# A change to a kernel

A Trainium2 kernel in raw Bass. Each change is traced through the code before it is run; then its result is given, and at the end why.

## The inputs

From the reference program:

~~~python
kernel_name = 'mk_dlrm_tower_d1_rec_r8_b570c2'
~~~

The reference program's inputs, by name, type and shape:

~~~text
dense_ctx: float32 [1024, 16]
ids: int32 [1024, 40]
tbl_0: float32 [125000, 16]
tbl_1: float32 [125000, 16]
tbl_2: float32 [1000, 16]
tbl_3: float32 [125000, 16]
tbl_4: float32 [1250, 16]
tbl_5: float32 [125000, 16]
tbl_6: float32 [125000, 16]
tbl_7: float32 [12500, 16]
tbl_8: float32 [1000, 16]
tbl_9: float32 [12500, 16]
tbl_10: float32 [12500, 16]
tbl_11: float32 [1000, 16]
tbl_12: float32 [125000, 16]
tbl_13: float32 [12500, 16]
tbl_14: float32 [125000, 16]
tbl_15: float32 [125000, 16]
tbl_16: float32 [125000, 16]
tbl_17: float32 [1250, 16]
tbl_18: float32 [1250, 16]
tbl_19: float32 [1000, 16]
tbl_20: float32 [125000, 16]
tbl_21: float32 [1250, 16]
tbl_22: float32 [1000, 16]
tbl_23: float32 [1250, 16]
tbl_24: float32 [1250, 16]
tbl_25: float32 [125000, 16]
tbl_26: float32 [12500, 16]
tbl_27: float32 [12500, 16]
tbl_28: float32 [1250, 16]
tbl_29: float32 [125000, 16]
tbl_30: float32 [125000, 16]
tbl_31: float32 [125000, 16]
tbl_32: float32 [1000, 16]
tbl_33: float32 [1250, 16]
tbl_34: float32 [12500, 16]
tbl_35: float32 [1000, 16]
tbl_36: float32 [1000, 16]
tbl_37: float32 [1000, 16]
tbl_38: float32 [1000, 16]
tbl_39: float32 [1000, 16]
W_top1: float32 [400, 512]
b_top1: float32 [512]
W_top2: float32 [512, 256]
b_top2: float32 [256]
W_top3: float32 [256, 1]
L0_rec_k0: float32 [128, 40, 40]
L0_rec_k1: float32 [128, 128, 40]
L0_rec_k2: float32 [128, 128, 40]
~~~

## The kernel

This version passes the check below. Parts that the changes do not touch are left out, as marked.

~~~python
from contextlib import ExitStack
import concourse.bass as bass
from concourse import mybir
F32 = mybir.dt.float32
F32R = mybir.dt.float32r
I32 = mybir.dt.int32
ALU = mybir.AluOpType
ACT = mybir.ActivationFunctionType
AX = mybir.AxisListType
P = 128
M, D = 40, 16
BATCH = 1024
QC = 512
QB = QC // D
QUADS = BATCH // QB
BB = P // D
JB = QC // P
BLOCKS = QUADS * JB
TB = P // BB
PARTIES = [*((first, 2 * TB) for first in range(0, BLOCKS - 2 * TB, 2 * TB)),
           (BLOCKS - 2 * TB, TB), (BLOCKS - TB, TB)]
ENDS = [first + size for first, size in PARTIES]
PARTY = max(size for first, size in PARTIES)
PARTY_OF_BLOCK = [i for i, (first, size) in enumerate(PARTIES) for k in range(size)]
MC = QC // P
CHUNKS = M // MC
M1 = M + 1
UNITS = [(0, 0, QC // 2), (0, QC // 2, QC // 2), *((n, 0, QC) for n in range(1, QUADS))]
UNIT_OF_BLOCK = [v for v, (n, at, cols) in enumerate(UNITS) for j in range(cols // P)]
UNIT_OF_QUAD = [1, *range(2, QUADS + 1)]
PACK = P // QB
EACH = M // PACK
HALF_PACK, HALF_EACH = 2 * PACK, EACH // 2
TURNS = 3
GP = TURNS * M
GROUPS = (M // 2 + 1) // TURNS
FIRST = GROUPS
ROWS = M + M // 2
HALF_ROWS = M + M // 2 + M // 10
PAIRS = ((0, 2), (2, 4), (4, 6), (6, 7))
HALF_PARTS = (0, 2, 4, 7)
NA = [5] * BLOCKS
NA[2:10:2] = [4] * 4
NA[BLOCKS - 2:] = [6, 7]
ND = [CHUNKS - n for n in NA]
YA, YD = 2, 3
RING = 8
A_LIST = [(b, a) for b in range(BLOCKS) for a in range(NA[b])]
V_LIST = [(b, c) for b in range(BLOCKS) for c in range(ND[b])]
A_AT = {chunk: i for i, chunk in enumerate(A_LIST)}
V_AT = {chunk: i for i, chunk in enumerate(V_LIST)}
SUMS_BEFORE = [sum(max(n - 1, 0) for n in NA[:b]) for b in range(BLOCKS + 1)]
AHEAD = [CHUNKS - n for n in ND]
# ... lines 54 to 56 left out
LATE_SUMS = 5
# ... lines 58 to 76 left out
SLOTS = slots()
_times = [b + a / NA[b] for b, a in A_LIST] + [BLOCKS]
GATHERS_AT = [min((QUADS - 2) * EACH, 3 + int(_t * EACH / JB) + min(int(_t / 2), EACH - 3)) for _t in _times]
FRONT = {"first": (-24,), "pair": (-20, -13, -6, 2), "layer1": (1, 3, 5, 7, 8, 10, 11), "scalars": (17,),
# ... lines 81 to 86 left out
FRONT_OF_HALF = {"first": ((0, 5),), "pair": ((0, 6), (0, 7), (0, 8), (0, 9)),
# ... lines 88 to 92 left out
FRONTS = {2: FRONT_OF_2, 3: FRONT_OF_3, 4: FRONT_OF_4}
GB = 2
GRAMS = BLOCKS // GB
HALF = P // 2
HB = BB // 2
TURNED_AT = GB * HB * M1
MERGE_AT, MERGE_LATE_AT = 1, 4
GRAM_PLACES = [(GB * n + 3, 7) for n in range(GRAMS - 1)]
GRAM_PLACES[0:2] = (4, 6), (6, 9)
GRAM_AT = {at: n for n, at in enumerate(GRAM_PLACES)}
L3_FROM, L3_PARTS = 29, 14
Z_AFTER = L3_FROM + L3_PARTS
def chunks_after(b, u):
    ended = sum(end <= b for end in ENDS[:-1])
    return ended - 1, (b - ENDS[ended - 1] + 1) * CHUNKS + u if ended else -1
def place(name, i, v):
    if v <= 2:
        return (FRONT_OF_HALF, FRONT_OF_1)[v - 1][name][i]
    n = v - 1
    return divmod((n - 1) * JB * CHUNKS + FRONTS.get(n, FRONT)[name][i], CHUNKS)
STEPS_AT = {}
for _name in FRONT:
    for _v in range(1, len(UNITS)):
        for _i in range(len(FRONT[_name])):
            STEPS_AT.setdefault(place(_name, _i, _v), []).append((_name, _i, _v))
def grams_before(at):
    return sum(gram < at for gram in GRAM_PLACES)
def front_steps(b, u):
    return STEPS_AT.get((b, u), ())
def cin_tower(nc, e_rows, e_half, dense_t, ids, base, table, w1, b1, w2, b2, w3, k0_first, k0_second, k1_t, k2_t, out):
    B = BATCH
    H1, H2 = w1.shape[1], w2.shape[1]
    F1, F2 = H1 // P, H2 // P
    DC = dense_t.shape[0]
    with ExitStack() as ctx:
        def sb(name, shape, dt=F32):
            return ctx.enter_context(nc.sbuf_tensor(name, shape, dt))
        def shared(name, shape):
            with nc.sbuf_tensor(name, shape, F32) as tensor:
                pass
            return tensor, sb(name + "_late", shape, F32R)
        def sem(name):
            return ctx.enter_context(nc.semaphore(name))
        ids_all = sb("ids_all", [P, QUADS, EACH], I32)
        base_sb = sb("base_sb", [P, 2, EACH], I32)
        e = [sb(f"e{i}", [P, EACH * D]) for i in range(3)]
        rotated_even = sb("rotated0", [P, GROUPS + 1, QC])
        rotated_odd, rotated_late = shared("rotated1", [P, GROUPS + 1, QC])
        rotated = [rotated_even, rotated_odd]
        k0s = sb("k0s", [GP, GROUPS, P])
        x1h = [sb(f"x1h{i}", [P, QC], F32R) for i in range(2)]
        x1l = [sb(f"x1l{i}", [P, QC], F32R) for i in range(2)]
        ec = [sb(f"ec{i}", [P, JB, M]) for i in range(4)]
        k1h = sb("k1h", [P, M * P], F32R)
        k1l = sb("k1l", [P, M * P], F32R)
        k2, k2_late = shared("k2", [P, M * P])
        scaled = sb("scaled", [P, RING, QC])
        k0b = scaled[0:GP, 0:2, :].rearrange("p a b -> p (a b)")[:, 0:GROUPS * P]\
            .rearrange("p (g o) -> p g o", g=GROUPS)
        partial = sb("partial", [P, 2, 2 * MC, P])
        acc = partial[:, :, 0:MC, :]
        sums = partial[:, :, MC:2 * MC, :].rearrange("p a k o -> p a (k o)")
        x2 = [sb(f"x2{i}", [P, P]) for i in range(2 * GB)]
        mask = sb("mask", [P, BB])
        ebd = [sb(f"ebd{i}", [P, JB, BB, M1]) for i in range(2)]
        G_all, G_late = shared("G", [P, M1 * PARTY * BB])
        k1_raw = G_all[:, 0:M * P]
        def G_of(i):
            size = PARTIES[i][1] * BB
            return G_all[:, 0:M1 * size].rearrange("p (m b) -> p m b", b=size)
        ident = sb("ident", [P, P])
        z = [sb(f"z{i}", [P, B]) for i in range(3)]
        late = rotated[0][:].rearrange("p g c -> p (g c)")
        w1z = late[:, 0:3 * H1].rearrange("p (k n) -> p k n", k=3)
        w2s = late[:, 3 * H1:3 * H1 + F1 * H2].rearrange("p (k n) -> p k n", k=F1)
        context = late[:, 3 * H1 + F1 * H2:4 * H1 + F1 * H2 + B]
        w1d, dense = context[:, 0:H1], context[:, H1:H1 + B]
        CONTEXT_ROWS = [slice(32 * k, 32 * k + DC) for k in range(3)]
        w1z_flat, w2_flat = late[:, 0:3 * H1], late[:, 3 * H1:3 * H1 + F1 * H2]
        w3s = sb("w3s", [P, F2])
        b1s = sb("b1s", [P, F1])
        b2s = sb("b2s", [P, F2])
        rows_late = rotated_late[:].rearrange("p g c -> p (g c)")
        G_half = G_late[:, M1 * TB * BB:2 * M1 * TB * BB]
        def pieces(buffer, first, count):
            return [buffer[:, k * QC:(k + 1) * QC] for k in range(first, first + count)]
        w1z_hi, w1z_lo = rows_late[:, 0:3 * H1], rows_late[:, 3 * H1:6 * H1]
        relu = [*pieces(rotated_odd[:].rearrange("p g c -> p (g c)"), 6, 2),
                *pieces(G_all[:, M1 * TB * BB:2 * M1 * TB * BB], 9, 1)]
        context_split = G_half[:, 6 * QC:9 * QC]
        w1d_split, dense_split = context_split[:, 0:H1], context_split[:, H1:H1 + B]
        w2_hi, w2_lo = k1h[:, 0:F1 * H2], k1h[:, 2 * QC:2 * QC + F1 * H2]
        w3_hi, w3_lo = k1h[:, 4 * QC:4 * QC + F2], k1h[:, 4 * QC + F2:4 * QC + 2 * F2]
        z_hi = [pieces(G_half, 0, 3), pieces(k1h, 5, 3)]
        z_lo = [pieces(G_half, 3, 3), [*pieces(k1h, 8, 2), *pieces(k1l, 0, 1)]]
        h_hi = {(half, 0): pieces(k1l, 1, F1) for half in range(2)}
        h_lo = {(half, 0): [*pieces(k1l, 1 + F1 + F2, 3), x1h[0][:]] for half in range(2)}
        h_hi[0, 1], h_lo[0, 1] = pieces(k1l, 1 + F1, F2), [x1l[0][:], x1h[1][:]]
        h_hi[1, 1], h_lo[1, 1] = pieces(k2_late, 0, F2), pieces(k2_late, F2, F2)
        hidden = (F1, F2, 1)
        JOBS = [(half, layer, f) for half, layer in ((0, 0), (0, 1), (1, 0), (1, 1), (0, 2), (1, 2))
                for f in range(hidden[layer])]
        PARTS = [job for job in JOBS if job[1] < 2]
        JOBS_FIRST, JOBS_NEXT = F1 - 1, F1
        y = partial[0:1, 0, :, :].rearrange("p k o -> p (k o)")
        def bank(name):
            return ctx.enter_context(nc.psum_tensor(name, [P, QC], F32))
# ... lines 200 to 203 left out
        mlp_banks = [f_ps, *y_act, *y_dve]
        ids_in, k0_in, k2_in, late_in = sem("ids_in"), sem("k0_in"), sem("k2_in"), sem("late_in")
        ids_first_in = sem("ids_first_in")
        k1_in = [sem(f"k1_in{part}") for part in range(CHUNKS // 2)]
# ... lines 208 to 214 left out
        pool_const, ids_ready, sum_step = sem("pool_const"), sem("ids_ready"), sem("sum_step")
        context_cleared = sem("context_cleared")
        scalars_turned, l1_step, ya_ready, yd_ready = (
            sem("scalars_turned"), sem("l1_step"), sem("ya_ready"), sem("yd_ready"))
        g_done, z3_done, mlp_done = sem("g_done"), sem("z3_done"), sem("mlp_done")
        k1h_ready, k1_copied, first_copied, ec_ready, x1h_ready = (
            sem("k1h_ready"), sem("k1_copied"), sem("first_copied"), sem("ec_ready"), sem("x1h_ready"))
        scaled_ready, g_out, z_out, mlp_out, split_high = (
            sem("scaled_ready"), sem("g_out"), sem("z_out"), sem("mlp_out"), sem("split_high"))
# ... lines 224 to 228 left out
        STORES, LOADS = 2, TURNS
        def lane(v, lanes):
            return lanes if v == 0 else UNITS[v][0] % lanes
        def gathered_count(v):
            n = UNITS[v][0]
            if v == 0:
                return 16 * HALF_EACH
            return 16 * (HALF_EACH if n % 3 == 0 else EACH) + 16 * EACH * (n // 3)
        def stored_count(v):
            return 16 * STORES * (1 if v == 0 else UNITS[v][0] // 2 + 1)
        def loaded_count(v):
            return 16 * LOADS * (1 if v == 0 else UNITS[v][0] // 2 + 1)
        def placed_count(n):
            return 16 * BB * (n // 2 + 1)
        def sums_count(b):
            return SUMS_BEFORE[b + 1]
        def used_count(i):
            b, a = A_LIST[i]
            return SUMS_BEFORE[b] + max(a, 1)
        def seeded_count(b):
            return MC * (V_AT[b, 0] + 1)
        def block_count(b):
            return MC * (V_AT[b, ND[b] - 1] + 1)
        LATE = 11 * 16
        K1_PARTS = CHUNKS // 2
        def e_rows_of(v):
            n, at, cols = UNITS[v]
            if v < 2:
                return e_half[v * HALF_ROWS:(v + 1) * HALF_ROWS, :]
            return e_rows[n * ROWS:(n + 1) * ROWS, :]
        def load_rows(engine, v, first_group, end_group, landed):
            n, at, cols = UNITS[v]
            for a in range(TURNS):
                dst = rotated[n % 2][a * M:(a + 1) * M, first_group:end_group, at:at + cols]
                rows = e_rows_of(v)
                row = 0 if first_group == FIRST else TURNS * first_group + a
                rows = rows[row:row + M, :]
                (down, _), (across, _) = rows.ap
                src = bass.AP(tensor=rows.tensor, offset=rows.offset,
                              ap=[[down, M], [TURNS * down, end_group - first_group], [across, cols]])
                engine.dma_start(dst, src).then_inc(landed, 16)
        block = ctx.enter_context(nc.Block())
        @block.sync
        def _(sp):
            def store(v):
                n, at, cols = UNITS[v]
                sp.wait_ge(gathered[lane(v, 3)], gathered_count(v))
                pack, each = (HALF_PACK, HALF_EACH) if v < 2 else (PACK, EACH)
                rows = e_rows_of(v)
                (down, _), (across, _) = rows.ap
                for again in range(STORES):
                    row = again * M
                    fields = -(-M // 2 // pack) if again else each
                    first = HALF_EACH if v == 1 else 0
                    dst = bass.AP(tensor=rows.tensor, offset=rows.offset + row * down,
                                  ap=[[D * across, P], [pack * down, fields], [across, D]])
                    src = e[n % 3][:, first * D:(first + fields) * D]
                    sp.dma_start(dst, src.rearrange("p (g d) -> p g d", d=D)).then_inc(stored[lane(v, 2)], 16)
            def load(v):
                n, at, cols = UNITS[v]
                sp.wait_ge(stored[lane(v, 2)], stored_count(v))
                if n >= 2:
                    sp.wait_ge(l1_step, GROUPS * (UNIT_OF_QUAD[n - 2] + 1))
                if v == 0:
                    for first, end, landed in zip(HALF_PARTS, HALF_PARTS[1:], half_in):
                        load_rows(sp, v, first, end, landed)
                else:
                    load_rows(sp, v, FIRST, FIRST + 1, first_in[lane(v, 2)])
                    load_rows(sp, v, 0, GROUPS, groups_in[lane(v, 2)])
            def place_diagonal(n):
                sp.wait_ge(ec_ready, UNIT_OF_QUAD[n] + 1)
                if n >= 2:
                    sp.wait_ge(g_done, JB // GB * (n - 1))
                for b in range(BB):
                    rows = slice(b * D, (b + 1) * D)
                    sp.dma_start(ebd[n % 2][rows, :, b, 0:M], ec[n % 4][rows, :, :]).then_inc(placed[n % 2], 16)
            ids_of = ids.rearrange("p (n g) -> p n g", g=EACH)
            sp.dma_start(ids_all[:, 0:1, :], ids_of[:, 0:1, :]).then_inc(ids_first_in, 16)
            sp.dma_start(base_sb[:], base.rearrange("p (k g) -> p k g", g=EACH)).then_inc(ids_first_in, 16)
            for part in range(K1_PARTS):
                cols = slice(part * 2 * QC, (part + 1) * 2 * QC)
                sp.dma_start(k1_raw[:, cols], k1_t[:, cols]).then_inc(k1_in[part], 16)
            sp.dma_start(k0s[:], k0_first).then_inc(k0_in, 16)
            sp.dma_start(k0b[:], k0_second).then_inc(k0_in, 16)
            sp.dma_start(ids_all[:, 1:QUADS, :], ids_of[:, 1:QUADS, :]).then_inc(ids_in, 16)
            store(0)
            load(0)
            store(1)
            load(1)
            store(2)
            load(2)
            sp.wait_ge(ebd_cleared, 1)
            place_diagonal(0)
            store(UNIT_OF_QUAD[2])
            load(UNIT_OF_QUAD[2])
            for n in range(QUADS):
                if n + 3 < QUADS:
                    store(UNIT_OF_QUAD[n + 3])
                    load(UNIT_OF_QUAD[n + 3])
                if n + 1 < QUADS:
                    place_diagonal(n + 1)
                if n == 1:
                    sp.dma_start(k2[:], k2_t).then_inc(k2_in, 16)
                    sp.dma_start(w3s[:], w3).then_inc(late_in, 16)
                    sp.dma_start(b1s[:], b1).then_inc(late_in, 16)
                    sp.dma_start(b2s[:], b2).then_inc(late_in, 16)
            sp.wait_ge(l1_step, GROUPS * (len(UNITS) - 1))
            sp.dma_start(w1z, w1[0:3 * P, :].rearrange("(k p) n -> p k n", p=P)).then_inc(late_in, 16)
            sp.dma_start(w2s, w2.rearrange("(k p) n -> p k n", p=P)).then_inc(late_in, 16)
            sp.wait_ge(context_cleared, 1)
            for rows in CONTEXT_ROWS:
                sp.dma_start(w1d[rows, :], w1[3 * P:3 * P + DC, :]).then_inc(late_in, 16)
                sp.dma_start(dense[rows, :], dense_t).then_inc(late_in, 16)
            sp.wait_ge(mlp_out, len(JOBS))
            sp.dma_start(out, y).then_inc(out_done, 16)
            sp.wait_ge(out_done, 16)
        SPLITS = [*((z[i][:, 0:QC], z_hi[0][i], z_lo[0][i]) for i in range(3)), (w1z_flat, w1z_hi, w1z_lo),
                  (w1d, w1d_split, None), (dense, dense_split, None), (w2_flat, w2_hi, w2_lo), (w3s[:], w3_hi, w3_lo),
                  *((z[i][:, QC:2 * QC], z_hi[1][i], z_lo[1][i]) for i in range(3))]
        SPLIT_W1, SPLIT_CONTEXT, SPLIT_W2, SPLIT_W3, SPLIT_Z = 4, 6, 7, 8, 9
        SPLITS_AT = {(BLOCKS - 7, 4): 0, (BLOCKS - 7, 7): 1, (BLOCKS - 6, 4): 2, (BLOCKS - 4, 4): 3, (BLOCKS - 4, 8): 4,
                     (BLOCKS - 3, 4): 5}
        @block.gpsimd
        def _(pool):
            def gather(n, g):
                if n >= 3 and g == 0:
                    pool.wait_ge(stored[(n - 3) % 2], stored_count(UNIT_OF_QUAD[n - 3]))
                pool.indirect_dma_start(e[n % 3][:, g * D:(g + 1) * D], None, table,
                                        bass.IndirectOffsetOnAxis(ap=ids_all[:, n, g:g + 1], axis=0))\
                    .then_inc(gathered[3 if n == 0 and g < HALF_EACH else n % 3], 16)
            nc.gpsimd.memset(mask[:], 1.0).then_inc(pool_const, 1)
            nc.gpsimd.memset(ident[:], 0.0).then_inc(pool_const, 1)
            pool.wait_ge(pool_const, 2)
            nc.gpsimd.affine_select(out=ident[:], in_=ident[:], compare_op=ALU.not_equal, fill=1.0, base=0,
                                    pattern=[[-1, P]], channel_multiplier=1).then_inc(pool_const, 1)
            nc.gpsimd.affine_select(out=mask[:], in_=mask[:], compare_op=ALU.is_ge, fill=0.0, base=0,
                                    pattern=[[-D, BB]], channel_multiplier=1).then_inc(pool_const, 1)
            pool.wait_ge(pool_const, 4)
            nc.gpsimd.affine_select(out=mask[:], in_=mask[:], compare_op=ALU.is_ge, fill=0.0, base=D - 1,
                                    pattern=[[D, BB]], channel_multiplier=-1).then_inc(pool_const, 1)
            pool.wait_ge(ids_first_in, 32)
            nc.gpsimd.tensor_tensor(ids_all[:, 0, :], ids_all[:, 0, :], base_sb[:, 0, :], ALU.add).then_inc(ids_ready, 1)
            pool.wait_ge(ids_ready, 1)
            for g in range(EACH):
                gather(0, g)
            pool.wait_ge(ids_in, 16)
            nc.gpsimd.tensor_tensor(ids_all[:, 1:QUADS, :], ids_all[:, 1:QUADS, :], base_sb[:, 1:2, :]
                                    .to_broadcast([P, QUADS - 1, EACH]), ALU.add).then_inc(ids_ready, 1)
            pool.wait_ge(ids_ready, 2)
            for g in range(EACH):
                gather(1, g)
            def add_chunk(i):
                b, a = A_LIST[i]
                pool.wait_ge(scaled_ready, i + 1)
                into = sums[:, b % 2, :]
                if a == 1:
                    if b >= 2 + LATE_SUMS:
                        pool.wait_ge(acc_step, seeded_count(b - 2))
                    elif b >= 2:
                        pool.wait_ge(x2_ready, b - 1)
                    first = scaled[:, (i - 1) % RING, :]
                else:
                    pool.wait_ge(sum_step, SUMS_BEFORE[b] + a - 1)
                    first = into
                nc.gpsimd.tensor_tensor(into, first, scaled[:, i % RING, :], ALU.add).then_inc(sum_step, 1)
            for i, (b, a) in enumerate(A_LIST):
                for q in range(GATHERS_AT[i - 1] if i else 0, GATHERS_AT[i]):
                    gather(2 + q // EACH, q % EACH)
                if (b, a) == (BLOCKS - JB - 2, 0):
                    pool.wait_ge(l1_step, GROUPS * (len(UNITS) - 1))
                    nc.gpsimd.memset(context, 0.0).then_inc(context_cleared, 1)
                if a > 0:
                    add_chunk(i)
        @block.tensor
        def _(pe):
            def wait_g_ps(scalars_before, grams_before, parties_before):
                pe.wait_ge(ec_ready, scalars_before)
                if grams_before:
                    pe.wait_ge(g_out, grams_before)
                if parties_before:
                    pe.wait_ge(z_out, parties_before)
            def scalars(v):
                n, at, cols = UNITS[v]
                pe.wait_ge(first_in[lane(v, 2)], loaded_count(v))
                if v:
                    grams = grams_before(place("scalars", 0, v))
                    wait_g_ps(v, grams, sum(end < GB * grams for end in ENDS))
                for j in range(at // P, (at + cols) // P):
                    ins = nc.tensor.transpose(g_ps[:, TURNED_AT + j * M:TURNED_AT + (j + 1) * M], rotated[n % 2][0:M, FIRST, j * P:(j + 1) * P],
                                              ident[0:M, 0:M])
                ins.then_inc(scalars_turned, 1)
            def layer1(v, g):
                n, at, cols = UNITS[v]
                pe.wait_ge(pair_ready, len(PAIRS) * v + g // 2 + 1)
                if g == 0 and v:
                    pe.wait_ge(z1_out, v)
                    grams = grams_before(place("layer1", 0, v))
                    if grams:
                        pe.wait_ge(g_out, grams)
                nc.tensor.matmul(x1_ps[:, at:at + cols], k0s[:, g, :], rotated[n % 2][0:GP, g, at:at + cols],
                                 start=(g == 0), stop=(g == GROUPS - 1)).then_inc(l1_step, 1)
            def layer2(kind, b, c, met=set()):
                n, j, v = b // JB, b % JB, UNIT_OF_BLOCK[b]
# ... lines 432 to 448 left out
                nc.tensor.matmul(dst[:], hi, k1l[:, cols], start=False, stop=False)
                nc.tensor.matmul(dst[:], lo, k1h[:, cols], start=False, stop=True).then_inc(ready, 1)
            def gram(n):
                last = GB * n + GB - 1
                pe.wait_ge(x2_ready, last + 1)
                pe.wait_ge(placed[last // JB % 2], placed_count(last // JB))
                at = GRAM_PLACES[n] if n < len(GRAM_PLACES) else (BLOCKS, 0)
                wait_g_ps(1 + sum(at > place("scalars", 0, v) for v in range(1, len(UNITS))), n, PARTY_OF_BLOCK[GB * n])
                units = 1 + sum(at > place("layer1", GROUPS - 1, v) for v in range(1, len(UNITS)))
                assert units == 1 + sum(at > place("layer1", 0, v) for v in range(1, len(UNITS)))
# ... lines 459 to 467 left out
            def layer3(i, first_field, end_field):
                samples = PARTIES[i][1] * BB
                if first_field == 0:
                    pe.wait_ge(g_out, ENDS[i] // GB)
                    at = GRAM_PLACES[ENDS[i] // GB - 1] if ENDS[i] < BLOCKS else (BLOCKS, 0)
                    pe.wait_ge(ec_ready, 1 + sum(at >= place("scalars", 0, v) for v in range(1, len(UNITS))))
                    if i == 0:
                        pe.wait_ge(k2_in, 16)
# ... lines 476 to 482 left out
            pe.wait_ge(k0_ready, 1)
            for g in range(GROUPS):
                layer1(0, g)
            pe.wait_ge(k1l_ready, CHUNKS)
            for b in range(BLOCKS):
                for u, chunk in enumerate(SLOTS[b]):
                    if chunk is not None:
# ... lines 490 to 500 left out
                            layer1(v, i)
            def dense_layer(done):
                half, layer, f = JOBS[done]
                bank = done % len(mlp_banks)
                if done >= len(mlp_banks):
                    pe.wait_ge(mlp_out, done - len(mlp_banks) + 1)
                elif 1 <= bank <= YA:
                    pe.wait_ge(scaled_ready, len(A_LIST))
                elif bank > YA:
                    pe.wait_ge(acc_step, MC * len(V_LIST))
                ps = mlp_banks[bank][0:P if layer < 2 else 1, :]
                if layer == 0:
                    factors = [(w1z_hi[:, i * H1 + f * P:i * H1 + (f + 1) * P], w1z_lo[:, i * H1 + f * P:i * H1 + (f + 1) * P],
                                z_hi[half][i], z_lo[half][i]) for i in range(3)]
                    pe.wait_ge(split_low, SPLIT_CONTEXT)
                    nc.tensor.matmul(ps, w1d_split[:, f * P:(f + 1) * P], dense_split[:, half * QC:(half + 1) * QC],
                                     start=True, stop=False)
                else:
                    wh, wl, size = (w2_hi, w2_lo, H2) if layer == 1 else (w3_hi, w3_lo, 1)
                    width = min(P, size)
                    factors = [(wh[:, i * size + f * width:i * size + (f + 1) * width],
                                wl[:, i * size + f * width:i * size + (f + 1) * width],
                                h_hi[half, layer - 1][i], h_lo[half, layer - 1][i]) for i in range(hidden[layer - 1])]
                    pe.wait_ge(split_low, SPLIT_W2 if layer == 1 else SPLIT_W3)
                for i, (wh_i, wl_i, in_hi, in_lo) in enumerate(factors):
                    if layer == 0 and half == 1:
                        pe.wait_ge(split_low, SPLIT_Z + i)
                    if layer and f == 0:
                        pe.wait_ge(h_low, PARTS.index((half, layer - 1, i)) + 1)
                    nc.tensor.matmul(ps, wh_i, in_hi, start=(layer > 0 and i == 0), stop=False)
                    nc.tensor.matmul(ps, wl_i, in_hi, start=False, stop=False)
                    ins = nc.tensor.matmul(ps, wh_i, in_lo, start=False, stop=(i == len(factors) - 1))
                ins.then_inc(mlp_done, 1)
            for done in range(JOBS_FIRST):
                dense_layer(done)
            gram(GRAMS - 1)
            for done in range(JOBS_FIRST, JOBS_NEXT):
                dense_layer(done)
            layer3(len(PARTIES) - 1, 0, M)
            for done in range(JOBS_NEXT, len(JOBS)):
                dense_layer(done)
        @block.scalar
        def _(act):
            def copy_first(v):
                n, at, cols = UNITS[v]
                act.wait_ge(first_in[lane(v, 2)], loaded_count(v))
                if v:
                    act.wait_ge(pair_ready, len(PAIRS) * v)
                nc.scalar.copy(f_ps[0:GP, 0:cols], rotated[n % 2][0:GP, FIRST, at:at + cols]).then_inc(first_copied, 1)
            def take_scalars(v):
                n, at, cols = UNITS[v]
                act.wait_ge(scalars_turned, v + 1)
                if v and place("scalars", 0, v) in GRAM_AT:
                    act.wait_ge(g_done, GRAM_AT[place("scalars", 0, v)] + 1)
                if n >= 4:
                    act.wait_ge(acc_step, block_count(JB * (n - 3) - 1))
                    act.wait_ge(placed[n % 2], placed_count(n - 4))
                first, end = at // P, (at + cols) // P
                nc.scalar.copy(ec[n % 4][:, first:end, :], g_ps[:, TURNED_AT + first * M:TURNED_AT + end * M]
                               .rearrange("p (j m) -> p j m", m=M))\
                    .then_inc(ec_ready, 1)
            def take_x1(v):
                n, at, cols = UNITS[v]
                act.wait_ge(l1_step, GROUPS * (v + 1))
                nc.scalar.copy(x1h[n % 2][:, at:at + cols], x1_ps[:, at:at + cols]).then_inc(x1h_ready, 1)
            def scale_chunk(b, a):
                i, n, j = A_AT[b, a], b // JB, b % JB
                act.wait_ge(ya_ready, i + 1)
                if a == 0:
                    act.wait_ge(ec_ready, UNIT_OF_BLOCK[b] + 1)
                if i >= RING:
                    act.wait_ge(sum_step, used_count(i - RING))
                for k in range(MC):
                    m = a * MC + k
                    ins = nc.scalar.activation(scaled[:, i % RING, k * P:(k + 1) * P], y_act[i % YA][:, k * P:(k + 1) * P],
                                               ACT.Copy, scale=ec[n % 4][:, j, m:m + 1])
                ins.then_inc(scaled_ready, 1)
            def take_gram(n):
                act.wait_ge(g_done, n + 1)
                i = PARTY_OF_BLOCK[GB * n]
                first = (GB * n - PARTIES[i][0]) * BB
                if first == 0 and n:
                    act.wait_ge(z3_done, i)
                into = G_of(i)[:, :, first:first + GB * BB].rearrange("p m (i h b) -> p h i b m", i=GB, h=2)
                for half, bank in enumerate((g_ps, x1_ps)):
                    ins = nc.scalar.copy(into[:, half], bank[:, 0:GB * HB * M1].rearrange("p (i b m) -> p i b m", i=GB, m=M1))
                ins.then_inc(g_out, 1)
            def take_z2(i):
                first, size = PARTIES[i]
                samples = slice(first * BB, (first + size) * BB)
                act.wait_ge(g_out, ENDS[i] // GB)
                nc.scalar.copy(z[1][:, samples], G_of(i)[:, M, :]).then_inc(z2_out, 1)
            def take_z(i):
                first, size = PARTIES[i]
                samples = slice(first * BB, (first + size) * BB)
                act.wait_ge(z3_done, i + 1)
                nc.scalar.copy(z[2][:, samples], g_ps[:, 0:size * BB]).then_inc(z_out, 1)
            def split(n):
                if n == 0:
                    act.wait_ge(z_out, 2)
                    act.wait_ge(z1_out, UNIT_OF_QUAD[QC // QB - 1] + 1)
                if n == 3:
                    act.wait_ge(l1_step, GROUPS * len(UNITS))
                    act.wait_ge(late_in, LATE)
                if n == 8:
                    act.wait_ge(z1_out, len(UNITS))
                source, hi, lo = SPLITS[n]
                nc.scalar.copy(hi, source).then_inc(split_high, 1)
            for part in range(CHUNKS):
                cols = slice(part * QC, (part + 1) * QC)
                act.wait_ge(k1_in[part * K1_PARTS // CHUNKS], 16)
                nc.scalar.copy(k1h[:, cols], k1_raw[:, cols]).then_inc(k1h_ready, 1)
                if part >= len(k1_banks):
                    act.wait_ge(k1l_ready, part - len(k1_banks) + 1)
                nc.scalar.copy(k1_banks[part % len(k1_banks)][:], k1_raw[:, cols]).then_inc(k1_copied, 1)
                if part == CHUNKS - 1:
                    act.wait_ge(stored[lane(0, 2)], stored_count(0))
                    load_rows(act, 0, FIRST, FIRST + 1, first_in[lane(0, 2)])
            copy_first(0)
            take_scalars(0)
            take_x1(0)
            for b in range(BLOCKS):
                for u, chunk in enumerate(SLOTS[b]):
# ... lines 624 to 626 left out
                        take_gram(GRAM_AT[b, u])
                    party, passed = chunks_after(b, u)
                    if passed == Z_AFTER:
                        take_z2(party)
                        take_z(party)
                    for name, i, v in front_steps(b, u):
                        if name == "first":
                            copy_first(v)
                        elif name == "ec":
                            take_scalars(v)
                        elif name == "x1_high":
                            take_x1(v)
                    if (b, u) in SPLITS_AT:
                        split(SPLITS_AT[b, u])
            def take_layer(done):
                half, layer, f = JOBS[done]
                act.wait_ge(mlp_done, done + 1)
                ps = mlp_banks[done % len(mlp_banks)]
                if layer == 2:
                    nc.scalar.copy(y[:, half * QC:(half + 1) * QC], ps[0:1, :]).then_inc(mlp_out, 1)
                    return
                part = PARTS.index((half, layer, f))
                if part >= len(relu):
                    act.wait_ge(h_low, part - len(relu) + 1)
                bias = (b1s, b2s)[layer][:, f:f + 1]
                nc.scalar.activation(relu[part % len(relu)], ps[:], ACT.Relu, bias=bias).then_inc(mlp_out, 1)
            for done in range(JOBS_FIRST):
                take_layer(done)
                split(6 + done)
            take_gram(GRAMS - 1)
            take_z2(len(PARTIES) - 1)
            for done in range(JOBS_FIRST, JOBS_NEXT):
                take_layer(done)
            act.wait_ge(z2_out, len(PARTIES))
            split(9)
            take_z(len(PARTIES) - 1)
            act.wait_ge(z_out, len(PARTIES))
            split(10)
            for done in range(JOBS_NEXT, len(JOBS)):
                take_layer(done)
        @block.vector
        def _(dve):
            def pair(v, i):
                n, at, cols = UNITS[v]
                first, end = PAIRS[i]
                if i == 0:
                    dve.wait_ge(first_copied, v + 1)
                if v == 0:
                    if first in HALF_PARTS:
                        dve.wait_ge(half_in[HALF_PARTS.index(first)], 16 * LOADS)
                elif i == 0:
                    dve.wait_ge(groups_in[lane(v, 2)], loaded_count(v))
                rows = rotated[n % 2][0:GP, first:end, at:at + cols]
                own = f_ps[0:GP, 0:cols].rearrange("p (a c) -> p a c", a=1).to_broadcast([GP, end - first, cols])
                nc.vector.tensor_tensor(rows, own, rows, ALU.mult).then_inc(pair_ready, 1)
            def take_x1(v):
                n, at, cols = UNITS[v]
                dve.wait_ge(x1h_ready, v + 1)
                nc.vector.tensor_tensor(x1l[n % 2][:, at:at + cols], x1_ps[:, at:at + cols],
                                        x1h[n % 2][:, at:at + cols].bitcast(F32), ALU.subtract).then_inc(x1l_ready, 1)
            def take_z1(v):
                n, at, cols = UNITS[v]
                nc.vector.tensor_reduce(z[0][:, (n * QC + at) // D:(n * QC + at + cols) // D],
                                        x1_ps[:, at:at + cols].rearrange("p (b d) -> p b d", d=D),
                                        AX.X, ALU.add).then_inc(z1_out, 1)
            def sum_chunk(b, c):
                i, n, j = V_AT[b, c], b // JB, b % JB
                dve.wait_ge(yd_ready, i + 1)
                if c == 0:
# ... lines 696 to 713 left out
            def merge(b):
                dve.wait_ge(acc_step, block_count(b))
                if b >= 2 * GB:
                    dve.wait_ge(g_done, (b - 2 * GB) // GB + 1)
                if b < LATE_SUMS:
                    dve.wait_ge(sum_step, sums_count(b))
                terms = partial[:, b % 2, 0:2 * MC if b < LATE_SUMS else MC, :]
                nc.vector.tensor_reduce(x2[b % (2 * GB)][:], terms.rearrange("p k o -> p o k"), AX.X, ALU.add)\
                    .then_inc(x2_ready, 1)
            def split(n):
                source, hi, lo = SPLITS[n]
                dve.wait_ge(split_high, n + 1)
                if lo is None:
                    rows = CONTEXT_ROWS[1 if hi is w1d_split else 2]
                    source, hi = source[rows, :], hi[rows, :]
                    lo = hi
                nc.vector.tensor_tensor(lo, source, hi.bitcast(F32), ALU.subtract).then_inc(split_low, 1)
# ... lines 731 to 733 left out
            for i in range(2):
                last = nc.vector.tensor_copy(ebd[i][:, :, :, M], mask[:].rearrange("p (a b) -> p a b", a=1)
                                             .to_broadcast([P, JB, BB]))
            last.then_inc(ebd_cleared, 1)
            for part in range(CHUNKS):
                cols = slice(part * QC, (part + 1) * QC)
                dve.wait_ge(k1h_ready, part + 1)
                dve.wait_ge(k1_copied, part + 1)
                nc.vector.tensor_tensor(k1l[:, cols], k1_banks[part % len(k1_banks)][:], k1h[:, cols].bitcast(F32),
                                        ALU.subtract).then_inc(k1l_ready, 1)
                if part == CHUNKS // 2:
# ... lines 745 to 750 left out
            for b in range(BLOCKS):
                for u, chunk in enumerate(SLOTS[b]):
                    if chunk is not None and chunk[0] == "V":
                        sum_chunk(*chunk[1:])
                    if b and u == (MERGE_LATE_AT if b <= LATE_SUMS else MERGE_AT):
                        merge(b - 1)
                    for name, i, v in front_steps(b, u):
                        if name == "pair":
                            pair(v, i)
                        elif name == "x1_low":
                            take_x1(v)
                        elif name == "z1":
                            take_z1(v)
                    if (b, u) in SPLITS_AT:
                        split(SPLITS_AT[b, u])
            merge(BLOCKS - 1)
            def take_layer(part):
                half, layer, f = PARTS[part]
                dve.wait_ge(mlp_out, JOBS.index((half, layer, f)) + 1)
                full, hi = relu[part % len(relu)], h_hi[half, layer][f]
                if half and layer == 0:
                    dve.wait_ge(mlp_done, JOBS.index((0, 1, F2 - 1)) + 1)
                elif half and f == 0:
                    dve.wait_ge(z3_done, len(PARTIES))
                nc.vector.tensor_copy(hi, full).then_inc(h_high, 1)
                dve.wait_ge(h_high, part + 1)
                nc.vector.tensor_tensor(h_lo[half, layer][f], full, hi.bitcast(F32), ALU.subtract).then_inc(h_low, 1)
            for part in range(JOBS_FIRST):
                take_layer(part)
                split(6 + part)
            for part in range(JOBS_FIRST, JOBS_NEXT):
                take_layer(part)
            split(9)
            split(10)
            for part in range(JOBS_NEXT, len(PARTS)):
                take_layer(part)
def kernel(**inputs):
    import numpy as np
    import concourse.bacc as bacc
    from concourse.bass_utils import run_bass_kernel_spmd
    a = {k: np.asarray(v) for k, v in inputs.items()}
    tables = [a[f"tbl_{m}"] for m in range(M)]
    starts = [0]
    for t in tables:
        starts.append(starts[-1] + t.shape[0])
    by_quad = a["ids"].reshape(QUADS, QB, EACH, PACK).transpose(3, 1, 0, 2).reshape(P, QUADS, EACH)
    by_half = a["ids"][0:QB].reshape(2, QB // 2, HALF_EACH, HALF_PACK).transpose(3, 1, 0, 2).reshape(P, 1, EACH)
    ids = np.concatenate([by_half, by_quad[:, 1:]], axis=1).reshape(P, QUADS * EACH)
    starts = np.array(starts[:M], a["ids"].dtype)
    base_quad = np.repeat(starts.reshape(EACH, PACK).T.reshape(PACK, 1, EACH), QB, axis=1).reshape(P, EACH)
    base_half = np.repeat(starts.reshape(HALF_EACH, HALF_PACK).T.reshape(HALF_PACK, 1, HALF_EACH), QB // 2, axis=1)\
        .reshape(P, HALF_EACH)
    base = np.concatenate([base_half, base_half, base_quad], axis=1)
    k0, k1, k2 = a["L0_rec_k0"], a["L0_rec_k1"], a["L0_rec_k2"]
    own = np.arange(M)
    first, second = [], []
    for g in range(GROUPS):
        for t in range(TURNS):
            shift = TURNS * g + t
            other = (own + shift) % M
            first.append(k0[:, own, other].T)
            second.append(k0[:, other, own].T if 0 < shift < M // 2 else np.zeros((M, P), k0.dtype))
    k0_first, k0_second = (np.stack(rows).reshape(GROUPS, GP, P).transpose(1, 0, 2) for rows in (first, second))
    H1, H2 = a["W_top2"].shape
    arrays = {
        "dense_t": a["dense_ctx"].T, "ids": ids, "base": base, "table": np.concatenate(tables),
        "w1": a["W_top1"], "b1": a["b_top1"].reshape(H1 // P, P).T, "w2": a["W_top2"],
        "b2": a["b_top2"].reshape(H2 // P, P).T, "w3": a["W_top3"].reshape(H2 // P, P).T,
        "k0_first": k0_first, "k0_second": k0_second,
        "k1_t": k1.transpose(1, 2, 0).reshape(P, M * P), "k2_t": k2.transpose(1, 2, 0).reshape(P, M * P),
    }
    arrays = {k: np.ascontiguousarray(v) for k, v in arrays.items()}
    nc = bacc.Bacc("TRN2", target_bir_lowering=False, num_devices=1)
    ap = {k: nc.dram_tensor("in_" + k, v.shape, mybir.dt.from_np(v.dtype), kind="ExternalInput").ap()
          for k, v in arrays.items()}
    B = a["ids"].shape[0]
    out = nc.dram_tensor("out_y", (1, B), F32, kind="ExternalOutput").ap()
    e_rows = nc.dram_tensor("e_rows", (QUADS * ROWS, QC), F32, kind="Internal").ap()
    e_half = nc.dram_tensor("e_half", (2 * HALF_ROWS, QC // 2), F32, kind="Internal").ap()
    cin_tower(nc, e_rows, e_half, ap["dense_t"], ap["ids"], ap["base"], ap["table"], ap["w1"], ap["b1"], ap["w2"], ap["b2"],
              ap["w3"], ap["k0_first"], ap["k0_second"], ap["k1_t"], ap["k2_t"], out)
    r = run_bass_kernel_spmd(nc, [{"in_" + k: v for k, v in arrays.items()}], core_ids=[0])
    return r.results[0]["out_y"].reshape(B, 1)
~~~

## The check

Each version is built for the chip and then run in the instruction-level simulator with its race detector on. The run must end, and the outputs must be finite and agree with the reference within bounds. A version can fail by a data race, a semaphore race, a deadlock, NaN or inf, wrong values, a read of memory that it has not written, or a refusal by the build. The simulator fills memory that was never written with NaN and refuses most reads of bytes that still belong to an earlier tile.

## Change 1, to the kernel above

~~~diff
--- before.py
+++ after.py
@@ -136,7 +136,7 @@
         ids_all = sb("ids_all", [P, QUADS, EACH], I32)
         base_sb = sb("base_sb", [P, 2, EACH], I32)
         e = [sb(f"e{i}", [P, EACH * D]) for i in range(3)]
-        rotated_even = sb("rotated0", [P, GROUPS + 1, QC])
+        rotated_even, late_low = shared("rotated0", [P, GROUPS + 1, QC])
         rotated_odd, rotated_late = shared("rotated1", [P, GROUPS + 1, QC])
         rotated = [rotated_even, rotated_odd]
         k0s = sb("k0s", [GP, GROUPS, P])
@@ -161,7 +161,7 @@
             size = PARTIES[i][1] * BB
             return G_all[:, 0:M1 * size].rearrange("p (m b) -> p m b", b=size)
         ident = sb("ident", [P, P])
-        z = [sb(f"z{i}", [P, B]) for i in range(3)]
+        z, z_low = zip(*(shared(f"z{i}", [P, B]) for i in range(3)))
         late = rotated[0][:].rearrange("p g c -> p (g c)")
         w1z = late[:, 0:3 * H1].rearrange("p (k n) -> p k n", k=3)
         w2s = late[:, 3 * H1:3 * H1 + F1 * H2].rearrange("p (k n) -> p k n", k=F1)
@@ -172,11 +172,10 @@
         w3s = sb("w3s", [P, F2])
         b1s = sb("b1s", [P, F1])
         b2s = sb("b2s", [P, F2])
-        rows_late = rotated_late[:].rearrange("p g c -> p (g c)")
         G_half = G_late[:, M1 * TB * BB:2 * M1 * TB * BB]
         def pieces(buffer, first, count):
             return [buffer[:, k * QC:(k + 1) * QC] for k in range(first, first + count)]
-        w1z_hi, w1z_lo = rows_late[:, 0:3 * H1], rows_late[:, 3 * H1:6 * H1]
+        w1z_hi, w1z_lo = pieces(G_half, 3, 3), pieces(late_low[:].rearrange("p g c -> p (g c)"), 0, 3)
         relu = [*pieces(rotated_odd[:].rearrange("p g c -> p (g c)"), 6, 2),
                 *pieces(G_all[:, M1 * TB * BB:2 * M1 * TB * BB], 9, 1)]
         context_split = G_half[:, 6 * QC:9 * QC]
@@ -184,7 +183,7 @@
         w2_hi, w2_lo = k1h[:, 0:F1 * H2], k1h[:, 2 * QC:2 * QC + F1 * H2]
         w3_hi, w3_lo = k1h[:, 4 * QC:4 * QC + F2], k1h[:, 4 * QC + F2:4 * QC + 2 * F2]
         z_hi = [pieces(G_half, 0, 3), pieces(k1h, 5, 3)]
-        z_lo = [pieces(G_half, 3, 3), [*pieces(k1h, 8, 2), *pieces(k1l, 0, 1)]]
+        z_lo = [[z_low[i][:, half * QC:(half + 1) * QC] for i in range(3)] for half in range(2)]
         h_hi = {(half, 0): pieces(k1l, 1, F1) for half in range(2)}
         h_lo = {(half, 0): [*pieces(k1l, 1 + F1 + F2, 3), x1h[0][:]] for half in range(2)}
         h_hi[0, 1], h_lo[0, 1] = pieces(k1l, 1 + F1, F2), [x1l[0][:], x1h[1][:]]
@@ -325,6 +324,14 @@
                 if n + 3 < QUADS:
                     store(UNIT_OF_QUAD[n + 3])
                     load(UNIT_OF_QUAD[n + 3])
+                if n == QUADS - 2:
+                    sp.wait_ge(l1_step, GROUPS * (len(UNITS) - 1))
+                    sp.dma_start(w1z, w1[0:3 * P, :].rearrange("(k p) n -> p k n", p=P)).then_inc(late_in, 16)
+                    sp.dma_start(w2s, w2.rearrange("(k p) n -> p k n", p=P)).then_inc(late_in, 16)
+                    sp.wait_ge(context_cleared, 1)
+                    for rows in CONTEXT_ROWS:
+                        sp.dma_start(w1d[rows, :], w1[3 * P:3 * P + DC, :]).then_inc(late_in, 16)
+                        sp.dma_start(dense[rows, :], dense_t).then_inc(late_in, 16)
                 if n + 1 < QUADS:
                     place_diagonal(n + 1)
                 if n == 1:
@@ -332,22 +339,18 @@
                     sp.dma_start(w3s[:], w3).then_inc(late_in, 16)
                     sp.dma_start(b1s[:], b1).then_inc(late_in, 16)
                     sp.dma_start(b2s[:], b2).then_inc(late_in, 16)
-            sp.wait_ge(l1_step, GROUPS * (len(UNITS) - 1))
-            sp.dma_start(w1z, w1[0:3 * P, :].rearrange("(k p) n -> p k n", p=P)).then_inc(late_in, 16)
-            sp.dma_start(w2s, w2.rearrange("(k p) n -> p k n", p=P)).then_inc(late_in, 16)
-            sp.wait_ge(context_cleared, 1)
-            for rows in CONTEXT_ROWS:
-                sp.dma_start(w1d[rows, :], w1[3 * P:3 * P + DC, :]).then_inc(late_in, 16)
-                sp.dma_start(dense[rows, :], dense_t).then_inc(late_in, 16)
             sp.wait_ge(mlp_out, len(JOBS))
             sp.dma_start(out, y).then_inc(out_done, 16)
             sp.wait_ge(out_done, 16)
-        SPLITS = [*((z[i][:, 0:QC], z_hi[0][i], z_lo[0][i]) for i in range(3)), (w1z_flat, w1z_hi, w1z_lo),
+        SPLITS = [*((z[i][:, 0:QC], z_hi[0][i], z_lo[0][i]) for i in range(3)),
+                  *((w1z[:, i, :], w1z_hi[i], w1z_lo[i]) for i in range(3)),
                   (w1d, w1d_split, None), (dense, dense_split, None), (w2_flat, w2_hi, w2_lo), (w3s[:], w3_hi, w3_lo),
                   *((z[i][:, QC:2 * QC], z_hi[1][i], z_lo[1][i]) for i in range(3))]
-        SPLIT_W1, SPLIT_CONTEXT, SPLIT_W2, SPLIT_W3, SPLIT_Z = 4, 6, 7, 8, 9
-        SPLITS_AT = {(BLOCKS - 7, 4): 0, (BLOCKS - 7, 7): 1, (BLOCKS - 6, 4): 2, (BLOCKS - 4, 4): 3, (BLOCKS - 4, 8): 4,
-                     (BLOCKS - 3, 4): 5}
+        SPLIT_CONTEXT, SPLIT_W2, SPLIT_W3, SPLIT_Z = 8, 9, 10, 11
+        HIGHS_AT = {(BLOCKS - 20, 2): 0, (BLOCKS - 16, 2): 1, (BLOCKS - 12, 2): 2, (BLOCKS - 8, 2): 3, (BLOCKS - 8, 6): 4,
+                    (BLOCKS - 6, 0): 5, (BLOCKS - 6, 4): 6, (BLOCKS - 5, 2): 7}
+        LOWS_AT = {(BLOCKS - 20, 5): 0, (BLOCKS - 16, 5): 1, (BLOCKS - 12, 5): 2, (BLOCKS - 8, 5): 3, (BLOCKS - 8, 9): 4,
+                   (BLOCKS - 6, 3): 5, (BLOCKS - 6, 8): 6, (BLOCKS - 5, 6): 7}
         @block.gpsimd
         def _(pool):
             def gather(n, g):
@@ -394,7 +397,7 @@
             for i, (b, a) in enumerate(A_LIST):
                 for q in range(GATHERS_AT[i - 1] if i else 0, GATHERS_AT[i]):
                     gather(2 + q // EACH, q % EACH)
-                if (b, a) == (BLOCKS - JB - 2, 0):
+                if (b, a) == (BLOCKS - 2 * JB - 2, 0):
                     pool.wait_ge(l1_step, GROUPS * (len(UNITS) - 1))
                     nc.gpsimd.memset(context, 0.0).then_inc(context_cleared, 1)
                 if a > 0:
@@ -510,7 +513,7 @@
                     pe.wait_ge(acc_step, MC * len(V_LIST))
                 ps = mlp_banks[bank][0:P if layer < 2 else 1, :]
                 if layer == 0:
-                    factors = [(w1z_hi[:, i * H1 + f * P:i * H1 + (f + 1) * P], w1z_lo[:, i * H1 + f * P:i * H1 + (f + 1) * P],
+                    factors = [(w1z_hi[i][:, f * P:(f + 1) * P], w1z_lo[i][:, f * P:(f + 1) * P],
                                 z_hi[half][i], z_lo[half][i]) for i in range(3)]
                     pe.wait_ge(split_low, SPLIT_CONTEXT)
                     nc.tensor.matmul(ps, w1d_split[:, f * P:(f + 1) * P], dense_split[:, half * QC:(half + 1) * QC],
@@ -600,9 +603,8 @@
                     act.wait_ge(z_out, 2)
                     act.wait_ge(z1_out, UNIT_OF_QUAD[QC // QB - 1] + 1)
                 if n == 3:
-                    act.wait_ge(l1_step, GROUPS * len(UNITS))
                     act.wait_ge(late_in, LATE)
-                if n == 8:
+                if n == 10:
                     act.wait_ge(z1_out, len(UNITS))
                 source, hi, lo = SPLITS[n]
                 nc.scalar.copy(hi, source).then_inc(split_high, 1)
@@ -636,8 +638,8 @@
                             take_scalars(v)
                         elif name == "x1_high":
                             take_x1(v)
-                    if (b, u) in SPLITS_AT:
-                        split(SPLITS_AT[b, u])
+                    if (b, u) in HIGHS_AT:
+                        split(HIGHS_AT[b, u])
             def take_layer(done):
                 half, layer, f = JOBS[done]
                 act.wait_ge(mlp_done, done + 1)
@@ -652,16 +654,16 @@
                 nc.scalar.activation(relu[part % len(relu)], ps[:], ACT.Relu, bias=bias).then_inc(mlp_out, 1)
             for done in range(JOBS_FIRST):
                 take_layer(done)
-                split(6 + done)
+                split(8 + done)
             take_gram(GRAMS - 1)
             take_z2(len(PARTIES) - 1)
             for done in range(JOBS_FIRST, JOBS_NEXT):
                 take_layer(done)
             act.wait_ge(z2_out, len(PARTIES))
-            split(9)
+            split(11)
             take_z(len(PARTIES) - 1)
             act.wait_ge(z_out, len(PARTIES))
-            split(10)
+            split(12)
             for done in range(JOBS_NEXT, len(JOBS)):
                 take_layer(done)
         @block.vector
@@ -761,8 +763,8 @@
                             take_x1(v)
                         elif name == "z1":
                             take_z1(v)
-                    if (b, u) in SPLITS_AT:
-                        split(SPLITS_AT[b, u])
+                    if (b, u) in LOWS_AT:
+                        split(LOWS_AT[b, u])
             merge(BLOCKS - 1)
             def take_layer(part):
                 half, layer, f = PARTS[part]
@@ -777,11 +779,11 @@
                 nc.vector.tensor_tensor(h_lo[half, layer][f], full, hi.bitcast(F32), ALU.subtract).then_inc(h_low, 1)
             for part in range(JOBS_FIRST):
                 take_layer(part)
-                split(6 + part)
+                split(8 + part)
             for part in range(JOBS_FIRST, JOBS_NEXT):
                 take_layer(part)
-            split(9)
-            split(10)
+            split(11)
+            split(12)
             for part in range(JOBS_NEXT, len(PARTS)):
                 take_layer(part)
 def kernel(**inputs):
~~~

### Trace

1. Hunks in order.
   - `rotated0` becomes a `shared` pair, with F32R alias `late_low`.
   - `z` becomes three `shared` pairs, with aliases `z_low`.
   - `rows_late` goes. `w1z_hi` moves to `G_half` pieces 3 to 5, `w1z_lo` to `late_low` pieces 0 to 2.
   - `z_lo` moves to `z_low` columns.
   - SP: the loads of w1z, w2s, w1d and dense move into `n == QUADS - 2`, before `place_diagonal(31)`.
   - SPLITS has 13 entries, with new thresholds and `HIGHS_AT`/`LOWS_AT`.
   - Pool: the memset of `context` moves from block 122 to block 118.
   - PE: layer 0 factors are indexed as lists.
   - ACT: the `l1_step` wait at split 3 goes; the `z1_out` wait moves to split 10.
   - ACT and DVE: tail split numbers change.

2. Sizes. QUADS=32, BLOCKS=128, CHUNKS=10, GROUPS=7, 33 units. The old tail splits 6, 7, 8 followed by 9 and 10 give JOBS_FIRST=3, so F1=4 and H1=512. `h_hi[0, 1]` pairs with two low pieces, so F2=2 and H2=256. `late` holds w1z 0..1536, w2 1536..2560, context 2560..4096, which is all 8*512 columns. `w1z[:, i, :]` is columns 512i..512i+512, exactly `w1z_lo[i]`. `shared` frees and reallocates at one place as for `k2`, so no space grows. The generator finishes one pair before the next begins.

3. Split numbering. 0-2 z half 0, 3-5 w1z, 6 w1d, 7 dense, 8 w2, 9 w3, 10-12 z half 1. `SPLIT_CONTEXT` = 8 covers 0..7; W2 = 9 covers 8; W3 = 10 covers 9; `SPLIT_Z + i` = 11, 12, 13 covers 10, 11, 12. Both engines issue `8 + done` for 8, 9, 10, then 11 and 12. `n == 10` is the z[0] half 1 entry, which needs all 33 `z1_out`. The counts agree, and the w1d/w2 `lo is None` logic selects by identity with `w1d_split`, unchanged.

4. Do in-place lows destroy something still needed? DVE computes `source - hi` into the same elements, same index, with one wait on `split_high, n + 1`, which is after ACT's read of source. Later writes to z[0] come from `take_z1` at other columns: half 0 comes from units up to 16, covered by `z1_out` >= 17. z[1] and z[2] half 0 come from parties 0 and 1, blocks 0..63, covered by `z_out` >= 2. For half 1, split 11 has `z2_out` 5 and split 12 has `z_out` 5 in front. PE reads half 0 and half 1 at disjoint columns. The F32R readers' bytes are written by DVE through `z_low` and `late_low`, both F32R outputs. Closed by the `split_high` and `split_low` waits.

5. Is `G_half` free at block 108? `G_half` is columns 5248..10496. Party 2 (blocks 64..95) uses it; parties 3 and 4 have 16 blocks each, so columns 0..5248. Its PE readers are layer3(2). ACT's `take_z(2)` stands at passed=43, where b=96 gives 10+u, so (99, 3), and waits `z3_done` >= 3. The first high is (108, 2), later on ACT's queue. `take_z2(2)` also read G at (99, 3), earlier on the same queue. ScalarE is strict FIFO, and ACT has waited in between on work of other engines that depends on its own later output. Pieces 0-2, 3-5, 6-8 and relu's 9 are disjoint. Closed.

6. Removed `l1_step, GROUPS * len(UNITS)`. It guarded ACT and DVE writes into `rotated1`, read by unit 32 (n=31). Those split destinations no longer lie there. What still writes `rotated1` is `relu`, pieces 6 and 7, in `take_layer` after `mlp_done`, which PE raises behind unit 32's matmuls and transposes. PE matmuls complete in program order, so this closes.

7. SP loads at n=30. Even rotated's last user is unit 31 (n=30). `l1_step` >= 7*32 = 224 means units 0..31 did all layer 1 matmuls. w1z and w2s fill columns 0..2560, that is groups 0..4. `pair` of those groups precedes their matmul. Load(31) landed before that, and load(32) goes to `rotated1`. `late_in` still totals 11 DMAs = 176, the only value waited for.

8. Cycle? PE's `layer1` for v=31 is at 29*40+11 = 1171, so (117, 1). Pool at (118, 0) and SP at n=30 wait for it. SP reaches n=30 after `place_diagonal(30)`, which wants ec_ready 32 and g_done 58. Scalars v=31 is at 1177 = (117, 7); gram 57 is at (117, 7). ACT blocks on `late_in` only at (120, 2), later than what SP and Pool need. Pool has finished all sums before block 118 and all 300 gathers by then (3+295+7 is capped). `place_diagonal(31)` is delayed until `context_cleared`, but only grams 62 and 63 need quad 31 (last=125), gram 62 at (127, 7). No cycle in the printed lines.

9. Highs against lows: (108,2)/(108,5), (112), (116), (120,2)/(120,5), (120,6)/(120,9), (122,0)/(122,3), (122,4)/(122,8), (123,2)/(123,6). ACT's position is always earlier, in rising order. Slot 9 must exist for the low at (120, 9).

10. The memset of `context`. It clears columns 2560..4096, including group FIRST (3584..4096). Does anybody read FIRST after `l1_step` 224? `copy_first(31)` is before `pair_ready`, hence before. But `scalars(31)` transposes `rotated[0][0:M, FIRST, ...]` at (117, 7), after the layer 1 end at (117, 1). So `l1_step` alone does not order it.

11. The other chain: before reaching (118, 0), Pool ran `add_chunk` of (117, 4), with `pool.wait_ge(scaled_ready, i + 1)`. That needs ACT's scale, which needs PE's `ya_ready` for chunk (117, 4). If PE issues this chunk after (117, 7), the transpose has completed, by PE's in-order completion. NA[117]=5 of ten chunks; `_times` puts (117, 4) at 117.8, slot 8. Evenly interleaved A chunks would sit at 0, 2, 4, 6, 8 or one later. `slots` is left out, so the exact slot is not established; the printed timing points to 8 or 9, which orders it. The old placement at 122 had four blocks of margin.

12. After the memset, dense and w1d DMAs wait `context_cleared`, and SP's earlier accesses to these columns, its loads of the even quads, have long landed. ACT reads them after `late_in` 176, DVE after `split_high`. The DMA rows for context start at 0, 32, 64; the lows use rows k=1 and 2. Unchanged.

13. Operand rules: `w1z_hi[i][:, f*128:(f+1)*128]` is [128, 128] F32R, `z_lo` is [128, 512] F32R, output one bank. DVE's two SBUF inputs start in one quadrant. ACT's new [128, 512] copies are legal.

14. Weighing. Splits, aliases and counts close. The riskiest access is Pool's memset over FIRST against `scalars(31)`, closed by `scaled_ready` of chunk (117, 4) if that chunk stands in slot 8 or later, as `_times` suggests. A data race there is the leading failure otherwise. The forecast is a pass.

Verdict before the run: it passes the check (chance of passing: 77 in 100).

### Result

The version failed with a data race.

~~~text
RaceCondition: Single-core race (core 0)
READ(rotated0) without proper synchronization with prior op WRITE(rotated0) which is Pool instruction #801, but this READ is only synchronized with Pool instructions through #800.
Prior Instruction I-3170 :  PL Memset wait:S[l1_step]>=224 out=[dt.float32@rotated0_set+2560:[[4096, 128], [1, 1536]]] mode=Const constant=0  update:S[context_cleared]++1
Current Instruction I-9564 :  PE Matmult wait:S[z_out]>=4 out=[dt.float32@g_ps_set+328:[[512, 128], [1, 40]]] in=[dt.float32@ident_set:[[128, 40], [1, 40]], dt.float32@rotated0_set+3584:[[4096, 40], [1, 128]]] start_tensor_calc=True stop_tensor_calc=True is_transpose=True tile_size=(64, 128) tile_position=(0, 0) 
~~~

## Trying a fix

Step 10 names this race: memset #801 clears columns 2560 to 4095 behind `l1_step` >= 224, while the transpose I-9564 reads `rotated0` from 3584. Step 11's indirect order did not hold. Pool must wait for `scalars_turned` >= 32, the count after `scalars(31)`, the last even-buffer transpose.

~~~diff
--- before.py
+++ after.py
@@ -400,4 +400,5 @@
                 if (b, a) == (BLOCKS - 2 * JB - 2, 0):
                     pool.wait_ge(l1_step, GROUPS * (len(UNITS) - 1))
+                    pool.wait_ge(scalars_turned, len(UNITS) - 1)
                     nc.gpsimd.memset(context, 0.0).then_inc(context_cleared, 1)
                 if a > 0:
~~~

`len(UNITS) - 1` is 32, reached only when `scalars(31)` has finished, so the memset follows every reader of group FIRST. The context DMAs follow through `context_cleared`. The new risk is a cycle: Pool holds back block 118's sums until PE passes (117, 7). The ring of eight should carry ACT and PE there, although the left-out slots and DVE seeds leave doubt. A second race hidden by the first is also possible; a pass remains likely. Chance of passing: 84 in 100.

The patched version passed the check.

The run confirms that waiting for the 32nd `scalars_turned` removes the race and that the feared cycle over block 118's sums does not arise; the patched version was not run on a chip. The patch cures the fault and keeps the move to block 118. It gives up only the overlap of the memset, and of the Pool and SP work behind it, with PE's stretch up to (117, 7).

## Why change 1 failed

The rule that decides the case is that a counter orders only work that precedes its increment; it comes from the code and the message. Before the change, at `BLOCKS - JB - 2` = 122, Pool had already passed the `scaled_ready` waits for block 121. Those chunks likely stand behind (117, 7) on PE, whose matmuls complete in program order.

The Trainium skill's overview says that engines are independent and that unsynchronised access is a real hazard. A chip is exposed too: `ec` for quad 30 could be taken from zeros (not run).

The trace in hindsight. Step 10 found the exact pair and that `l1_step` does not order it. Step 11 then excused it: "the printed timing points to 8 or 9". `_times` feeds only `GATHERS_AT`, Pool's gather schedule; it does not place PE's chunks.

The printed code pointed the other way. From block `LATE_SUMS` on, `merge` reads only the `MC` accumulated terms and no longer waits on `sum_step`, while Pool, from block `2 + LATE_SUMS` on, waits for `seeded_count(b - 2)` before it reuses `sums`. So Pool's finished sum likely seeds the block's first V chunk. Block 117 has `ND` = 5 V chunks, which `merge(117)` at (118, 1) needs. If each slot holds one chunk, the first likely stands no later than (117, 7), and the A chunks likely come earlier.

Step 14 called the race the leading failure otherwise and still forecast a pass, though no printed wait closed it. The patched version supplies that wait directly, and the order it gives rests on no slot.

Step 3 also misnames an entry, which does not bear on the race: the two entries whose `lo` is `None` are w1d and dense, while w2 has `w2_lo`.

To carry over. When an overwrite is moved earlier, list every reader of the bytes and find a wait whose increment comes after each one. A counter of layer 1 matmuls does not cover a later transpose of the same buffer, and a Pool-side timing estimate is no evidence of PE order.
